# A change to a kernel

A Trainium2 kernel in Tile for eight cores. Each change is traced through the code before it is run; then its result is given, and at the end why.

## The inputs

From the reference program:

~~~python
kernel_name = 'mk_macaron_d1_jaxref_r8_3621d6'
_drawn_inputs = setup_float32
def setup_float32(seed: int=0):
    np.random.seed(seed)
    _w = jnp.asarray
    def _L0_attn_setup():
        import jax, jax.numpy as jnp
        import numpy as np
        B, N, DE, H, DH = (2, 128, 128, 16, 64)
        DK = H * DH
        MIN_EXP = -30.0
        EPS = 0.0001
        key = jax.random.key(0)
        ks = jax.random.split(key, 8)
        def g(i, shape, sc=1.0):
            return jax.random.normal(ks[i], shape, jnp.float32) * sc
        freqs = 10000.0 ** (-np.arange(DH // 2, dtype=np.float64) / (DH // 2))
        omega = jnp.asarray(np.tile(freqs[None, :], (H, 1)), jnp.float32)
        return {'x': g(0, (B, N, DE)), 'Wq': g(1, (DE, 2 * DK), 1.0 / np.sqrt(DE)), 'Wk': g(2, (DE, 2 * DK), 1.0 / np.sqrt(DE)), 'Wv': g(3, (DE, 2 * DK), 1.0 / np.sqrt(DE)), 'Wo': g(4, (2 * DK, DE), 1.0 / np.sqrt(2 * DK)), 'omega': omega, 'mu_raw': g(5, (H,)) - 2.0, 'sigma_raw': g(6, (H,)), 'eta_raw': jnp.ones((H,), jnp.float32), 'gamma_raw': jnp.ones((H,), jnp.float32), 'tau': jnp.ones((H,), jnp.float32), 'nu_raw': jnp.ones((H,), jnp.float32) * 4.0}
    _L0_attn_in = _L0_attn_setup()
    def _L0_ffn_setup():
        import jax, jax.numpy as jnp
        import numpy as np
        B, S, D = (4, 256, 128)
        E, K = (8, 2)
        H = 176
        key = jax.random.key(0)
        kx, kr, k1, k2, k3 = jax.random.split(key, 5)
        s = 0.02
        return {'x': jax.random.normal(kx, (B, S, D), dtype=jnp.float32), 'w_router': jax.random.normal(kr, (E, D), dtype=jnp.float32) * s, 'w1': jax.random.normal(k1, (E, D, H), dtype=jnp.float32) * s, 'w2': jax.random.normal(k2, (E, H, D), dtype=jnp.float32) * s, 'w3': jax.random.normal(k3, (E, D, H), dtype=jnp.float32) * s}
    _L0_ffn_in = _L0_ffn_setup()
    _d = {'L0_attn_x': _L0_attn_in['x'], 'L0_attn_Wq': _L0_attn_in['Wq'], 'L0_attn_Wk': _L0_attn_in['Wk'], 'L0_attn_Wv': _L0_attn_in['Wv'], 'L0_attn_Wo': _L0_attn_in['Wo'], 'L0_attn_omega': _L0_attn_in['omega'], 'L0_attn_mu_raw': _L0_attn_in['mu_raw'], 'L0_attn_sigma_raw': _L0_attn_in['sigma_raw'], 'L0_attn_eta_raw': _L0_attn_in['eta_raw'], 'L0_attn_gamma_raw': _L0_attn_in['gamma_raw'], 'L0_attn_tau': _L0_attn_in['tau'], 'L0_attn_nu_raw': _L0_attn_in['nu_raw'], 'L0_ffn_w_router': _L0_ffn_in['w_router'], 'L0_ffn_w1': _L0_ffn_in['w1'], 'L0_ffn_w2': _L0_ffn_in['w2'], 'L0_ffn_w3': _L0_ffn_in['w3']}
    _x0 = _d['L0_attn_x']
    _d['L0_attn_x'] = jax.random.normal(jax.random.fold_in(jax.random.key(0), 1), (8, 512, 128), dtype=_x0.dtype)
    del _x0
    return _d
def setup_float32(seed=0):
    import zlib
    import numpy as np
    out = dict(_drawn_inputs(seed))
    spreads = {'L0_attn_eta_raw': (1.0, 0.6),
     'L0_attn_gamma_raw': (1.0, 0.6),
     'L0_attn_tau': (1.0, 0.2),
     'L0_attn_nu_raw': (4.0, 0.6)}
    factors = {'L0_ffn_w_router': 8.0, 'L0_ffn_w1': 8.0, 'L0_ffn_w2': 8.0, 'L0_ffn_w3': 8.0}
    for name, (base, spread) in spreads.items():
        noise = np.random.default_rng([zlib.crc32(name.encode()), seed]).standard_normal(out[name].shape)
        drawn = base * np.exp(spread * noise) if base else spread * noise
        out[name] = jnp.asarray(drawn.astype(out[name].dtype))
    for name, factor in factors.items():
        out[name] = (out[name] * factor).astype(out[name].dtype)
    return out
def setup_inputs():
    return {k: jnp.asarray(v).astype(jnp.bfloat16) for k, v in setup_float32(0).items()}
~~~

## The kernel

This version passes the check below.

~~~python
import math
import concourse.bass as bass
import concourse.tile as tile
from concourse import mybir
A = mybir.ActivationFunctionType
O = mybir.AluOpType
F32, BF, F32R, I32 = mybir.dt.float32, mybir.dt.bfloat16, mybir.dt.float32r, mybir.dt.int32
GROUPS = [list(range(8))]
C8 = ("core_a", "core_b", "hbm")
NG = 4
MAGIC = 12582912.0
TWO_PI = 2.0 * math.pi
PI_HI = 6.28125
PI_LO = TWO_PI - PI_HI
def input_shard_spec():
    spec = {"L0_attn_x": (None, C8, None), "L0_attn_omega": (C8, None)}
    for n in ("mu_raw", "sigma_raw", "eta_raw", "gamma_raw", "tau", "nu_raw"):
        spec["L0_attn_" + n] = (C8,)
    return spec
def kernel(tc, ins, outs):
    nc = tc.nc
    V, S, P, T = nc.vector, nc.scalar, nc.gpsimd, nc.tensor
    out = outs[0]
    x = ins["L0_attn_x"]
    from contextlib import ExitStack
    EN = mybir.EngineType
    ACT, PE_, DVE_, POOL_ = EN.Activation, EN.PE, EN.DVE, EN.Pool
    with ExitStack() as es:
        es.enter_context(tc.manual_schedule(engines={ACT, PE_, DVE_, POOL_}))
        cst = es.enter_context(tc.tile_pool(name="cst", bufs=1))
        wk = es.enter_context(tc.tile_pool(name="wk", bufs=2))
        wk1 = es.enter_context(tc.tile_pool(name="wk1", bufs=1))
        wk3 = es.enter_context(tc.tile_pool(name="wk3", bufs=3))
        px = es.enter_context(tc.tile_pool(name="px", bufs=3, space=bass.MemoryType.PSUM))
        pt = es.enter_context(tc.tile_pool(name="pt", bufs=2, space=bass.MemoryType.PSUM))
        pm = es.enter_context(tc.tile_pool(name="pm", bufs=2, space=bass.MemoryType.PSUM))
        py = es.enter_context(tc.tile_pool(name="py", bufs=1, space=bass.MemoryType.PSUM))
        def mmt(shape, dtype=F32):
            return pm.tile(shape, dtype, name="mm", tag="mm")
        xb = cst.tile([128, NG, 128], BF, name="xb")
        w1 = cst.tile([128, 8, 176], BF, name="w1")
        w3 = cst.tile([128, 8, 176], BF, name="w3")
        w2 = cst.tile([128, 11, 128], BF, name="w2")
        prm = cst.tile([128, 6, 2], BF, name="prm")
        omrow = cst.tile([1, 2, 2, 32], BF, name="omrow")
        wr_b = cst.tile([8, 128], BF, name="wr_b")
        wq = cst.tile([128, 2, 128], BF, name="wq")
        wkk = cst.tile([128, 2, 128], BF, name="wkk")
        wv = cst.tile([128, 2, 128], BF, name="wv")
        wo = cst.tile([128, 2, 128], BF, name="wo")
        nc.sync.dma_start(out=xb[:], in_=x[:, :, :].rearrange("(g b) f d -> g (b f) d", g=NG).rearrange("g p d -> p g d"))
        nc.scalar.dma_start(out=wr_b[:], in_=ins["L0_ffn_w_router"][:, :])
        names = ("mu_raw", "sigma_raw", "eta_raw", "gamma_raw", "nu_raw", "tau")
        def load_param(eng, k):
            eng.dma_start(out=prm[:, k, :], in_=ins["L0_attn_" + names[k]][:].unsqueeze(0).to_broadcast([128, 2]))
        nc.sync.dma_start(out=w1[:], in_=ins["L0_ffn_w1"][:, :, :].rearrange("e d h -> d e h"))
        nc.scalar.dma_start(out=w3[:], in_=ins["L0_ffn_w3"][:, :, :].rearrange("e d h -> d e h"))
        om_d = ins["L0_attn_omega"]
        nc.sync.dma_start(out=omrow[:], in_=om_d[:, :].unsqueeze(0).unsqueeze(2).to_broadcast([1, 2, 2, 32]))
        load_param(nc.sync, 5)
        nc.sync.dma_start(out=w2[:], in_=ins["L0_ffn_w2"][:, :, :].rearrange("e h d -> (e h) d").rearrange("(c p) d -> p c d", p=128))
        pid = nc.sync.partition_id()
        for t, n in ((wq, "Wq"), (wkk, "Wk"), (wv, "Wv")):
            nc.sync.dma_start(out=t[:], in_=ins["L0_attn_" + n][:, :].rearrange("d (c k) -> d c k", c=2)[:, :, bass.ds(pid * 128, 128)])
        nc.sync.dma_start(out=wo[:], in_=ins["L0_attn_Wo"][:, :].rearrange("(c k) d -> k c d", c=2)[bass.ds(pid * 128, 128), :, :])
        S.preload_act_table_set("natural_log_exp_and_others")
        identf = cst.tile([128, 128], F32, name="identf")
        identb = cst.tile([128, 128], BF, name="identb")
        load_param(nc.gpsimd, 0)
        load_param(nc.gpsimd, 1)
        P.memset(identf[:], 0.0)
        P.affine_select(out=identf[:], in_=identf[:], pattern=[[-1, 128]], compare_op=O.not_equal, fill=1.0, base=0, channel_multiplier=1)
        for k in range(2, 5):
            load_param(nc.gpsimd, k)
        iot = wk.tile([128, 512], I32, name="iot", tag="L")
        sgn = cst.tile([128, 1], F32, name="sgn")
        V.memset(sgn[:], 1.0)
        for h in range(2):
            V.memset(sgn[64 * h + 32 : 64 * h + 64, :], -1.0)
        io = wk.tile([128, 2, 512], I32, name="io", tag="L")
        sel = cst.tile([128, 2, 2], BF, name="sel")
        V.memset(sel[:], 0.0)
        for h in range(2):
            V.memset(sel[64 * h : 64 * h + 64, 0, h : h + 1], 1.0)
            V.memset(sel[64 * h : 64 * h + 64, 1, h : h + 1], 0.25)
        mhalf = cst.tile([128, 1], F32, name="mhalf")
        V.memset(mhalf[:], -0.5)
        ebase = cst.tile([128, 1], F32, name="ebase")
        V.memset(ebase[:], math.e)
        halfpi = cst.tile([128, 1], F32, name="halfpi")
        V.memset(halfpi[:], math.pi / 2)
        onesb = cst.tile([128, 128], BF, name="onesb")
        V.memset(onesb[:], 1.0)
        cen = cst.tile([128, 128], BF, name="cen")
        V.tensor_copy(identb[:], identf[:])
        V.tensor_scalar(cen[:], identf[:], -1.0 / 128.0, None, O.add)
        AX = mybir.AxisListType.X
        def layernorm(srcs, dsts):
            n = len(srcs)
            st = wk.tile([128, 4, 6], F32, name="ln_st")
            mv = wk.tile([128, 4, 2], F32, name="ln_mv")
            rs = wk.tile([128, 4], F32, name="ln_rs")
            for k in range(n):
                V.bn_stats(out=st[:, k, :], in_=srcs[k])
            for k in range(n):
                V.bn_aggr(out=mv[:, k, :], in_=st[:, k, :])
            V.tensor_scalar(rs[:, 0:n], mv[:, 0:n, 1], 1e-5, None, O.add)
            yield
            P.tensor_tensor(out=rs[:, 0:n], in0=rs[:, 0:n], in1=mhalf[:].to_broadcast([128, n]), op=O.pow)
            yield
            for k in range(n):
                V.tensor_scalar(dsts[k], srcs[k], mv[:, k, 0:1], rs[:, k : k + 1], O.subtract, O.mult)
            yield
        def ffn_route(srcs, xTb, gt, pool_exp):
            n = len(srcs)
            xn = wk1.tile([128, 4, 128], F32, name="f_xn")
            yield from layernorm(srcs, [xn[:, k, :] for k in range(n)])
            pT = mmt([128, n, 128])
            for k in range(n):
                T.transpose(pT[:, k, :], xn[:, k, :], identf[:])
            xTf = wk1.tile([128, 4, 128], F32, name="f_xTf")
            yield
            V.tensor_copy(xTf[:, 0:n, :], pT[:])
            if pool_exp:
                V.tensor_copy(xTb, xTf[:, 0:n, :])
            else:
                S.copy(xTb, pT[:])
            yield
            pl = mmt([128, n, 8])
            for k in range(n):
                T.matmul(pl[:, k, :], xTf[:, k, :], wrT[:])
            lg = wk.tile([128, 4, 8], F32, name="f_lg")[:, 0:n, :]
            V.tensor_copy(lg, pl[:])
            yield
            top = wk.tile([128, 4, 8], F32, name="f_top")
            for k in range(n):
                V.max(top[:, k, :], lg[:, k, :])
            ex = wk.tile([128, 4, 8], F32, name="f_ex")[:, 0:n, :]
            df = wk.tile([128, 4, 8], F32, name="f_df")[:, 0:n, :]
            sm = wk.tile([128, 4], F32, name="f_sm")[:, 0:n]
            V.tensor_tensor(out=df, in0=lg, in1=top[:, 0:n, 0:1].to_broadcast([128, n, 8]), op=O.subtract)
            if pool_exp:
                P.tensor_tensor(out=ex, in0=ebase[:].unsqueeze(2).to_broadcast([128, n, 8]), in1=df, op=O.pow)
            else:
                S.activation(ex, df, A.Exp)
            V.tensor_tensor(out=gt, in0=lg, in1=top[:, 0:n, 1:2].to_broadcast([128, n, 8]), op=O.is_ge)
            yield
            V.reduce_sum(out=sm, in_=ex, axis=AX)
            V.tensor_tensor(out=gt, in0=gt, in1=ex, op=O.mult)
            V.reciprocal(sm, sm)
            V.tensor_scalar(sm, sm, 0.5, None, O.mult)
            V.tensor_tensor(out=gt, in0=gt, in1=sm.unsqueeze(2).to_broadcast([128, n, 8]), op=O.mult)
            yield
        TSETS = ((0, 2), (2, 5), (5, 8), (8, 11))
        def ffn_experts(n, xTb, gt, wa, wb, finish, po, first=True, scl=None, lag=3):
            hg = wk.tile([128, 4, 1408], BF, name="f_hg", tag="DG")
            late1, late2 = [], []
            def tr(k, c):
                lo, hi = TSETS[c]
                ph = mmt([128, hi - lo, 128], BF)
                for j in range(lo, hi):
                    T.transpose(ph[:, j - lo, :], hg[:, k, 128 * j : 128 * j + 128], identb[:])
                hT = wk3.tile([128, 3, 128], BF, name="f_hT", bufs=5)
                if (scl is None and (k + c) % 4 != 3) or (scl is not None and (k < n - 1 or c == 0)):
                    S.copy(hT[:, 0 : hi - lo, :], ph[:])
                else:
                    V.tensor_copy(hT[:, 0 : hi - lo, :], ph[:])
                late2.append((k, c, hT))
            def w2mm(k, c, hT):
                lo, hi = TSETS[c]
                for j in range(lo, hi):
                    T.matmul(po[:, k, :], hT[:, j - lo, :], w2[:, j, :], start=(first and k == 0 and j == 0), stop=(k == n - 1 and j == 10), skip_group_check=True)
                if c == 3:
                    finish(k, po[:, k, :])
            def pgate(c, k):
                pg = pt.tile([128, 352], F32, name="pg", tag="pp")
                T.matmul(pg[:], xTb[:, k, :], wa[:, 2 * c : 2 * c + 2, :].rearrange("p e h -> p (e h)"))
                sg = wk3.tile([128, 352], F32, name="f_sg")
                S.activation(sg[:], pg[:], A.Silu, scale=1.0 if scl is None else scl[:, k : k + 1])
                return sg
            items = [(c, k) for c in range(4) for k in range(n)] if scl is None else [(c, k) for k in range(n) for c in range(4)]
            nxt = pgate(*items[0])
            for i, (c, k) in enumerate(items):
                if True:
                    sg = nxt
                    if i + 1 < len(items):
                        nxt = pgate(*items[i + 1])
                    pu = px.tile([128, 352], F32, name="pu", tag="xp")
                    T.matmul(pu[:], xTb[:, k, :], wb[:, 2 * c : 2 * c + 2, :].rearrange("p e h -> p (e h)"))
                    for e in range(2):
                        V.scalar_tensor_tensor(
                            out=hg[:, k, 352 * c + 176 * e : 352 * c + 176 * e + 176],
                            in0=pu[:, 176 * e : 176 * e + 176],
                            scalar=gt[:, k, 2 * c + e : 2 * c + e + 1],
                            in1=sg[:, 176 * e : 176 * e + 176],
                            op0=O.mult,
                            op1=O.mult,
                        )
                    late1.append((k, c))
                    if len(late1) > lag:
                        tr(*late1.pop(0))
                    if late2 and late2[0][1] == 0 and k < n - 1 and scl is not None and len(late2) < 4:
                        pass
                    else:
                        while len(late2) > 2:
                            w2mm(*late2.pop(0))
                    yield
            while late1:
                tr(*late1.pop(0))
                if len(late2) > 1:
                    w2mm(*late2.pop(0))
                yield
            while late2:
                w2mm(*late2.pop(0))
            yield
        def run(gen):
            for _ in gen:
                pass
        def exchange(dst, src, **pat):
            with tc.collective(replica_groups=GROUPS, shared_outs=[dst], sems=1) as cc:
                inc = cc.remote_dma_broadcast_einops(dst, src, remote_sem=cc.sems[0], **pat)
                cc.wait_inc(cc.sems[0], inc, acquire=[dst])
        dtf = cst.tile([128, 2, 512], F32, name="dtf")
        xTb1 = cst.tile([128, NG, 128], F32R, name="xTb1")
        gt1 = cst.tile([128, NG, 8], F32, name="gt1")
        x1 = cst.tile([128, NG, 128], F32, name="x1")
        wr_ = wk.tile([128, 2, 8, 176], F32R, name="w13r", tag="DG")
        CS = cst.tile([128, 2, 512], BF, name="CS")
        ang = wk1.tile([128, 512], F32, name="ang", tag="M1")
        rn = wk1.tile([128, 512], F32, name="rn", tag="M2")
        mv1 = cst.tile([128, 4, 2], F32, name="mv1")
        rs1 = cst.tile([128, 4], F32, name="rs1")
        st = wk.tile([128, 4, 6], F32, name="ln_st")
        pT = mmt([128, NG, 128], BF)
        for g in range(NG):
            T.transpose(pT[:, g, :], xb[:, g, :], identb[:])
        xTr = wk1.tile([128, NG, 128], BF, name="xTr", tag="SQ")
        S.copy(xTr[:], pT[:])
        ps = mmt([128, 8], BF)
        T.transpose(ps[:], wr_b[:], identb[0:8, 0:8])
        for g in range(NG):
            V.bn_stats(out=st[:, g, :], in_=xb[:, g, :])
        wrT_b = cst.tile([128, 8], BF, name="wrT_b")
        V.tensor_copy(wrT_b[:], ps[:])
        wrT = cst.tile([128, 8], F32, name="wrT")
        for g in range(NG):
            V.bn_aggr(out=mv1[:, g, :], in_=st[:, g, :])
        V.tensor_scalar(rs1[:], mv1[:, :, 1], 1e-5, None, O.add)
        P.tensor_tensor(out=rs1[:], in0=rs1[:], in1=mhalf[:].to_broadcast([128, 4]), op=O.pow)
        P.iota(iot[:], pattern=[[1, 512]], base=0, channel_multiplier=0)
        pc = px.tile([128, 512], F32, name="pc", tag="xp")
        T.matmul(pc[:], cen[:], xTr[:].rearrange("p g t -> p (g t)"))
        pl = pt.tile([128, NG + 1, 8], F32, name="pl", tag="pp")
        T.matmul(pl[:, NG, :], onesb[:], wrT_b[:])
        for g in range(NG):
            T.matmul(pl[:, g, :], xTr[:, g, :], wrT_b[:])
        warm = px.tile([128, 512], F32, name="warm", tag="xp")
        for _ in range(5):
            T.matmul(warm[:], identb[:], xTr[:].rearrange("p g t -> p (g t)"))
        pom = mmt([128, 1])
        T.matmul(pom[:], omrow[:].rearrange("o h s d -> o (h s d)"), onesb[0:1, 0:1])
        em = cst.tile([128, 2], F32, name="em")
        ab = cst.tile([128, 4, 2], F32, name="ab")
        S.copy(xTb1[:].rearrange("p g t -> p (g t)"), pc[:])
        for c in range(4):
            P.tensor_copy(wr_[:, 1, 2 * c : 2 * c + 2], w3[:, 2 * c : 2 * c + 2])
        S.activation(em[:], prm[:, 0, :], A.Exp, scale=-1.0)
        S.copy(wr_[:, 0, 0:2], w1[:, 0:2])
        lg = wk.tile([128, 4, 8], F32, name="f_lg")
        top = wk.tile([128, 4, 8], F32, name="f_top")
        ex = wk.tile([128, 4, 8], F32, name="f_ex")
        df = wk.tile([128, 4, 8], F32, name="f_df")
        sm1 = wk.tile([128, 4], F32, name="f_sm")
        B8 = [128, 4, 8]
        V.tensor_tensor(out=lg[:], in0=mv1[:, :, 0:1].to_broadcast(B8), in1=pl[:, NG : NG + 1, :].to_broadcast(B8), op=O.mult)
        V.tensor_tensor(out=lg[:], in0=pl[:, 0:NG, :], in1=lg[:], op=O.subtract)
        for g in range(NG):
            V.max(top[:, g, :], lg[:, g, :])
        V.tensor_tensor(out=df[:], in0=lg[:], in1=top[:, :, 0:1].to_broadcast(B8), op=O.subtract)
        V.tensor_tensor(out=df[:], in0=df[:], in1=rs1[:].unsqueeze(2).to_broadcast(B8), op=O.mult)
        S.activation(ex[:], df[:], A.Exp)
        S.preload_act_table_set("silu_and_others")
        V.tensor_copy(wr_[:, 0, 2:4], w1[:, 2:4])
        V.tensor_tensor(out=gt1[:], in0=lg[:], in1=top[:, :, 1:2].to_broadcast(B8), op=O.is_ge)
        V.reduce_sum(out=sm1[:], in_=ex[:], axis=AX)
        V.tensor_tensor(out=gt1[:], in0=gt1[:], in1=ex[:], op=O.mult)
        V.reciprocal(sm1[:], sm1[:])
        V.scalar_tensor_tensor(out=sm1[:], in0=sm1[:], scalar=0.5, in1=rs1[:], op0=O.mult, op1=O.mult)
        V.tensor_tensor(out=gt1[:], in0=gt1[:], in1=sm1[:].unsqueeze(2).to_broadcast(B8), op=O.mult)
        V.tensor_copy(wr_[:, 0, 4:6], w1[:, 4:6])
        V.tensor_copy(wr_[:, 0, 6:8], w1[:, 6:8])
        om = cst.tile([128, 1], F32, name="om")
        V.tensor_tensor(out=om[:], in0=pom[:], in1=sgn[:], op=O.mult)
        V.tensor_scalar(ang[:], iot[:], om[:], None, O.mult)
        V.tensor_scalar(rn[:], ang[:], 1.0 / TWO_PI, MAGIC, O.mult, O.add)
        P.iota(io[:, 0, :], pattern=[[-1, 512]], base=384, channel_multiplier=1)
        P.iota(io[:, 1, :], pattern=[[1, 512]], base=0, channel_multiplier=-1)
        P.tensor_copy(wrT[:], wrT_b[:])
        mu = cst.tile([128, 2], F32, name="mu")
        nmu = cst.tile([128, 2], F32, name="nmu")
        sp = cst.tile([128, 4, 2], F32, name="sp")
        mask = cst.tile([128, 128], F32, name="mask")
        P.memset(mask[:], 0.0)
        P.affine_select(out=mask[:], in_=mask[:], pattern=[[-1, 128]], compare_op=O.is_ge, fill=-1e20, base=0, channel_multiplier=1)
        P.tensor_scalar(dtf[:], io[:], 0.0, None, O.max)
        def gathered(k):
            return (xT0[:, k] if k < 2 else xT1[:, k - 2]).rearrange("p r f -> p (r f)")
        xT0 = cst.tile([128, 2, 8, 64], BF, name="xT0")
        xT1 = cst.tile([128, 6, 8, 64], BF, name="xT1")
        st1 = cst.tile([128, 4, 6], F32, name="st1")
        mvs = cst.tile([128, 4, 2], F32, name="mvs")
        rss = cst.tile([128, 4], F32, name="rss")
        def share(g0, g1, dst):
            n = g1 - g0
            for k in range(g0, g1):
                V.bn_aggr(out=mvs[:, k, :], in_=st1[:, k, :])
            V.tensor_scalar(rss[:, g0:g1], mvs[:, g0:g1, 1], 1e-5, None, O.add)
            P.tensor_tensor(out=rss[:, g0:g1], in0=rss[:, g0:g1], in1=mhalf[:].to_broadcast([128, n]), op=O.pow)
            yield
            xn = wk.tile([128, 3, 128], BF, name="a_xn")
            for k in range(n):
                V.tensor_scalar(xn[:, k, :], x1[:, g0 + k, :], mvs[:, g0 + k, 0:1], rss[:, g0 + k : g0 + k + 1], O.subtract, O.mult)
            yield
            pT = mmt([128, n, 128], BF)
            for k in range(n):
                T.transpose(pT[:, k, :], xn[:, k, :], identb[:])
            mine = cst.tile([128, 2 * n, 64], BF, name=f"mine{g0}")
            V.tensor_copy(mine[:].rearrange("p b f -> p (b f)"), pT[:].rearrange("p n t -> p (n t)"))
            exchange(dst[:], mine[:], repeat="R p b f -> S p b R f")
        def finish1(k, po):
            V.tensor_tensor(out=x1[:, k, :], in0=po, in1=xb[:, k, :], op=O.add)
            V.bn_stats(out=st1[:, k, :], in_=x1[:, k, :])
        share0 = share(0, 1, xT0)
        share1 = share(1, 4, xT1)
        e1 = ffn_experts(NG, xTb1, gt1, wr_[:, 0], wr_[:, 1], finish1, py.tile([128, 4, 128], F32, name="po", tag="yp"), scl=rs1)
        rmu = cst.tile([128, 2], F32, name="rmu")
        nA = cst.tile([128, 2], F32, name="nA")
        AB = cst.tile([128, 2], F32, name="AB")
        ncoef = cst.tile([128, 2], F32, name="ncoef")
        cz = cst.tile([128, 2], F32, name="cz")
        rc = cst.tile([128, 2], F32, name="rc")
        rc32 = cst.tile([128, 2], F32, name="rc32")
        nrc = cst.tile([128, 2], F32, name="nrc")
        chain = iter((
            lambda: V.tensor_scalar(em[:], em[:], 1.0, None, O.add),
            lambda: V.reciprocal(mu[:], em[:]),
            lambda: V.tensor_scalar(mu[:], mu[:], 1e-4, None, O.add),
            lambda: V.tensor_scalar(nmu[:], mu[:], -1.0, None, O.mult),
            lambda: V.reciprocal(rmu[:], mu[:]),
            lambda: V.tensor_scalar(rmu[:], rmu[:], -0.5, None, O.mult),
            lambda: V.tensor_scalar(sp[:], prm[:, 1:5, :], 0.0, None, O.max),
        ))
        def step1(n):
            for _ in range(n):
                next(e1)
                next(chain, lambda: None)()
        cls, tmp = {}, {}
        def tables_a(h, j):
            hs = slice(h, h + 1)
            if j == 0:
                cls[h] = wk.tile([128, 2, 512], F32, name="cl", tag=("RO", "cl")[h])
            P.tensor_scalar(cls[h][:, j, :], dtf[:, j, :], nmu[:, hs], -30.0, O.mult, O.max)
        step1(2)
        V.tensor_scalar(rn[:], rn[:], -MAGIC, None, O.add)
        step1(2)
        V.scalar_tensor_tensor(out=ang[:], in0=rn[:], scalar=-PI_HI, in1=ang[:], op0=O.mult, op1=O.add)
        step1(1)
        tables_a(0, 0)
        step1(1)
        V.scalar_tensor_tensor(out=ang[:], in0=rn[:], scalar=-PI_LO, in1=ang[:], op0=O.mult, op1=O.add)
        step1(2)
        V.tensor_scalar(ang[:], ang[:], 3.1415925, -3.1415925, O.min, O.max)
        step1(1)
        next(share0)
        tables_a(0, 1)
        tables_a(1, 0)
        tables_a(1, 1)
        step1(1)
        next(share0)
        step1(2)
        run(share0)
        M = cst.tile([128, 256], BF, name="M")
        wvT = cst.tile([128, 2, 128], BF, name="wvT")
        S.activation(CS[:, 1, :], ang[:], A.Sin)
        step1(1)
        psv = mmt([128, 256], BF)
        for c in range(2):
            T.transpose(psv[:, 128 * c : 128 * c + 128], wv[:, c, :], identb[:])
        V.tensor_copy(wvT[:].rearrange("p c d -> p (c d)"), psv[:])
        S.activation(ang[:], ang[:], A.Abs)
        step1(1)
        for h in range(2):
            r = slice(64 * h, 64 * h + 64)
            psM = mmt([128, 128])
            for c in range(2):
                T.matmul(psM[:], wvT[r, c, :], wo[r, c, :], start=(c == 0), stop=(c == 1))
            V.tensor_copy(M[:, 128 * h : 128 * h + 128], psM[:])
            if h == 0:
                S.activation(CS[:, 0, :], ang[:], A.Sin, scale=-1.0, bias=halfpi[:])
            step1(1)
        EK = cst.tile([128, 2, 512], F32R, name="EK")
        EI = cst.tile([128, 2, 512], F32R, name="EI")
        RT = cst.tile([128, 2, 512], F32, name="RT")
        RA = cst.tile([128, 2, 512], F32, name="RA")
        TT = cst.tile([128, 2, 512], F32, name="TT")
        def tables_e(h):
            cl = cls[h]
            S.activation(EK[:, h, :], cl[:, 1, :], A.Exp)
            S.activation(EI[:, h, :], cl[:, 0, :], A.Exp, scale=-1.0)
        def tables_c(h):
            hs = slice(h, h + 1)
            cl = cls[h]
            e2 = wk.tile([128, 512], F32, name="e2", tag="G")
            S.activation(e2[:], cl[:, 0, :], A.Exp, scale=2.0)
            lv = wk.tile([128, 512], F32, name="lv", tag="L")
            S.activation(lv[:], e2[:], A.Ln, scale=nA[:, hs], bias=AB[:, hs])
            P.tensor_tensor(out=e2[:], in0=cl[:, 0, :], in1=lv[:], op=O.subtract)
            tmp[h] = (e2, lv)
        def tables_b(h):
            hs = slice(h, h + 1)
            e2, lv = tmp[h]
            S.activation(RT[:, h, :], e2[:], A.Exp, bias=nlnu[:, hs])
            P.tensor_copy(RA[:, h, 0:128], RT[:, h, 384:512])
            P.tensor_copy(RA[:, h, 128:512], RT[:, h, 128:512])
        def tables_d(h):
            hs = slice(h, h + 1)
            e2, lv = tmp[h]
            V.tensor_scalar(TT[:, h, :], lv[:], rc32[:, hs], None, O.mult)
            V.scalar_tensor_tensor(out=TT[:, h, 384:512], in0=mask[:], scalar=nrc[:, hs], in1=TT[:, h, 384:512], op0=O.mult, op1=O.add)
        S.activation(ab[:], prm[:, 1:5, :], A.Abs)
        S.preload_act_table_set("natural_log_exp_and_others")
        nlnu = cst.tile([128, 2], F32, name="nlnu")
        OFF = [0, 1024, 128, 512]
        NU = 16
        B = {}
        U = {}
        f4 = "p c j t -> p (c j) t"
        class Batch:
            pass
        def proj(b, k):
            if k == 0:
                B[b] = Batch()
                B[b].QK = wk.tile([128, 2, 2, 512], BF, name="QK")
                B[b].p = [None] * 4
            xt = gathered(b)
            j, c = divmod(k, 2)
            B[b].p[k] = mmt([128, 512])
            T.matmul(B[b].p[k][:], (wq, wkk)[j][:, c, :], xt)
        def proj_e(b, k):
            j, c = divmod(k, 2)
            S.activation(B[b].QK[:, c, j, :], B[b].p[k][:], A.Copy, scale=(1.0, -2.0)[j])
        def vproj(b, half):
            if half == 0:
                B[b].Vp = wk3.tile([128, 4, 256], BF, name="Vp", bufs=4)
                B[b].pv = [None, None]
            xt = gathered(b)
            p1 = mmt([128, 512])
            for k in range(2):
                J = 2 * half + k
                T.matmul(p1[:, 256 * k : 256 * k + 256], xt[:, 128 * J : 128 * J + 128], M[:])
            B[b].pv[half] = p1
        def vproj_e(b, half):
            S.copy(B[b].Vp[:, 2 * half : 2 * half + 2, :].rearrange("p j m -> p (j m)"), B[b].pv[half][:])
        def squares(b, k):
            if k == 0:
                B[b].SQ = wk1.tile([128, 2, 2, 512], BF, name="SQ")
            j, c = divmod(k, 2)
            P.tensor_tensor(out=B[b].SQ[:, c, j, :], in0=B[b].QK[:, c, j, :], in1=B[b].QK[:, c, j, :], op=O.mult)
        def norms(b):
            B[b].pn = mmt([128, 2, 4, 2])
            for j in range(2):
                for I in range(4):
                    for c in range(2):
                        T.matmul(B[b].pn[:, j, I, :], B[b].SQ[:, c, j, 128 * I : 128 * I + 128], sel[:, j, :], start=(c == 0), stop=(c == 1))
        def norms_e(b):
            B[b].nrm = wk.tile([128, 2, 4, 2], F32, name="nrm")
            V.tensor_copy(B[b].nrm[:], B[b].pn[:])
        def diag(b, h, j):
            if h == 0 and j == 0:
                B[b].DG = wk.tile([128, 2, 2, 4, 128], F32R, name="DG")
            P.tensor_tensor(
                out=B[b].DG[:, h, j, :, :],
                in0=identf[:].unsqueeze(1).to_broadcast([128, 4, 128]),
                in1=B[b].nrm[:, j, :, h].unsqueeze(2).to_broadcast([128, 4, 128]),
                op=O.mult,
            )
        def rope_mul(b, k):
            m = wk1.tile([128, 2, 2, 512], BF, name=f"M{k + 1}")
            if k == 0:
                B[b].m = []
            B[b].m.append(m)
            V.tensor_tensor(out=m[:].rearrange(f4), in0=B[b].QK[:].rearrange(f4), in1=CS[:, k, :].unsqueeze(1).to_broadcast([128, 4, 512]), op=O.mult)
        def rope_add(b, k):
            if k == 0:
                B[b].RO = wk.tile([128, 2, 2, 512], BF, name="RO")
                V.tensor_tensor(out=B[b].RO[:, 0], in0=B[b].m[0][:, 0], in1=B[b].m[1][:, 1], op=O.subtract)
            else:
                V.tensor_tensor(out=B[b].RO[:, 1], in0=B[b].m[0][:, 1], in1=B[b].m[1][:, 0], op=O.add)
        ROWS = (((0, 2), 0), ((3,), 512), ((1,), 1024))
        def scores(u, between=None):
            b, h = divmod(u, 2)
            RO, DG = B[b].RO, B[b].DG
            hp = slice(64 * h, 64 * h + 64)
            U[u] = Batch()
            U[u].bk = []
            for rows, o0 in ROWS:
                bk = px.tile([128, 512], F32, name="xp", tag="xp")
                w = 0
                for I in rows:
                    n = 128 * (I + 1)
                    X = bk[:, w : w + n]
                    w += n
                    T.matmul(X, DG[:, h, 0, I, :], EI[:, h, 512 - n : 512], start=True, stop=False, skip_group_check=True)
                    for c in range(2):
                        T.matmul(X, RO[hp, c, 0, 128 * I : 128 * I + 128], RO[hp, c, 1, 0:n], start=False, stop=False, skip_group_check=True)
                    for J in range(I + 1):
                        d = I - J
                        T.matmul(X[:, 128 * J : 128 * J + 128], EK[:, h, 128 * d : 128 * d + 128], DG[:, h, 1, J, :], start=False, stop=(J == I), skip_group_check=True)
                U[u].bk.append((bk, w, RA[:, h, :] if len(rows) == 2 else RT[:, h, 512 - w : 512], o0))
                if between is not None and o0 < 1024:
                    between(o0 // 512)
        def maha(u):
            L = U[u].L = wk.tile([128, 1280], F32, name="L")
            for bk, w, tab, o0 in U[u].bk:
                V.scalar_tensor_tensor(out=L[:, o0 : o0 + w], in0=bk[:, 0:w], scalar=0.0, in1=tab, op0=O.max, op1=O.mult)
        def logs(u):
            S.activation(U[u].L[:], U[u].L[:], A.Ln, bias=1.0)
        def logits(u):
            h = u % 2
            L = U[u].L
            U[u].mx = wk.tile([128, 4], F32, name="mx")
            for I in (3, 2, 1, 0):
                n = 128 * (I + 1)
                sl = slice(OFF[I], OFF[I] + n)
                V.tensor_tensor_reduce(out=L[:, sl], in0=L[:, sl], in1=TT[:, h, 512 - n : 512], scale=ncoef[:, h : h + 1], scalar=3.0e38, op0=O.add, op1=O.min, accum_out=U[u].mx[:, I : I + 1])
        def exps(u, rows):
            if rows[0] == 3:
                U[u].Pb = wk.tile([128, 1280], BF, name="Pb")
                U[u].sm = wk.tile([128, 4], F32, name="sm")
            for I in rows:
                n = 128 * (I + 1)
                sl = slice(OFF[I], OFF[I] + n)
                S.activation(U[u].Pb[:, sl], U[u].L[:, sl], A.Exp, bias=U[u].mx[:, I : I + 1], scale=-1.0, accum_out=U[u].sm[:, I : I + 1])
        def recip(u):
            V.reciprocal(U[u].sm[:], U[u].sm[:])
        def diag_r(u):
            U[u].DR = wk.tile([128, 4, 128], BF, name="DR")
            P.tensor_tensor(out=U[u].DR[:], in0=identf[:].unsqueeze(1).to_broadcast([128, 4, 128]), in1=U[u].sm[:].unsqueeze(2).to_broadcast([128, 4, 128]), op=O.mult)
        JS = ((0,), (1, 3), (2,))
        def ptrans(u, k):
            if k == 0:
                U[u].pp, U[u].PT = {}, {}
            pp = U[u].pp[k] = pt.tile([128, 512], F32, name="pp", tag="pp")
            w = 0
            for J in JS[k]:
                for I in range(J, 4):
                    T.matmul(pp[:, w : w + 128], U[u].Pb[:, OFF[I] + 128 * J : OFF[I] + 128 * J + 128], U[u].DR[:, I, :])
                    w += 128
        def ptrans_e(u, k):
            PT = U[u].PT[k] = wk3.tile([128, 512], BF, name="PT", bufs=4)
            w = sum(512 - 128 * J for J in JS[k])
            if k == 2:
                V.tensor_copy(PT[:, 0:w], U[u].pp[k][:, 0:w])
            else:
                S.copy(PT[:, 0:w], U[u].pp[k][:, 0:w])
        def values(u, k):
            b, h = divmod(u, 2)
            if h == 0 and k == 0:
                B[b].yp = py.tile([128, 512], F32, name="yp", tag="yp")
            w = 0
            for J in JS[k]:
                n = 512 - 128 * J
                T.matmul(B[b].yp[:, 128 * J : 512], B[b].Vp[:, J, 128 * h : 128 * h + 128], U[u].PT[k][:, w : w + n], start=(h == 0 and J == 0), stop=(h == 1 and J == 2), skip_group_check=True)
                w += n
        ysrc = {}
        yrcv = [cst.tile([128, 8, 2, 64], BF, name=f"yrcv{g}") for g in range(NG)]
        def y_out(b):
            g, bb = divmod(b, 2)
            if bb == 0:
                ysrc[g] = wk.tile([128, 2, 8, 64], BF, name="ysrc")
            V.tensor_copy(ysrc[g][:, bb, :, :].rearrange("p r f -> p (r f)"), B[b].yp[:])
            if bb == 1:
                exchange(yrcv[g][:], ysrc[g][:], rearrange="R p b S f -> S p R b f")
        x2 = cst.tile([128, NG, 128], F32, name="x2")
        xTb2 = cst.tile([128, NG, 128], BF, name="xTb2")
        gt2 = cst.tile([128, NG, 8], F32, name="gt2")
        ob = cst.tile([128, NG, 128], BF, name="ob")
        def route2(g0, g1, pool_exp):
            for g in range(g0, g1):
                pr = mmt([128, 128])
                for r in range(8):
                    T.matmul(pr[:], yrcv[g][:, r].rearrange("p b f -> p (b f)"), identb[:], start=(r == 0), stop=(r == 7))
                V.tensor_tensor(out=x2[:, g, :], in0=pr[:], in1=x1[:, g, :], op=O.add)
            yield
            yield from ffn_route([x2[:, g, :] for g in range(g0, g1)], xTb2[:, g0:g1, :], gt2[:, g0:g1, :], pool_exp)
        def experts2(g0, g1):
            n = g1 - g0
            og = cst.tile([128, n, 8, 128], BF, name=f"og{g0}")
            def fin(k, po):
                g = g0 + k
                V.tensor_tensor(out=ob[:, g, :], in0=po, in1=x2[:, g, :], op=O.add)
                if k < n - 1:
                    return
                exchange(og[:], ob[:, g0:g1, :], repeat="R p g f -> S p g R f")
                for j in range(n):
                    for bb in range(2):
                        eng = nc.sync if n > 1 or bb == 0 else nc.scalar
                        eng.dma_start(out=out[2 * (g0 + j) + bb, :, :].rearrange("(r f) d -> f r d", f=64), in_=og[64 * bb : 64 * bb + 64, j, :, :])
            yield from ffn_experts(g1 - g0, xTb2[:, g0:g1, :], gt2[:, g0:g1, :], w1, w3, fin, po2[:, g0:g1, :], g0 == 0)
        def filler(n):
            f = pt.tile([128, 512], F32, name="fill", tag="pp")
            for _ in range(n):
                T.matmul(f[:], identb[:], w1[:, 0:3, :].rearrange("p e h -> p (e h)")[:, 0:512])
        def squares_v(b, k):
            if k == 0 and b > 0:
                B[b].SQ = wk1.tile([128, 2, 2, 512], BF, name="SQ")
            j, c = divmod(k, 2)
            V.tensor_tensor(out=B[b].SQ[:, c, j, :], in0=B[b].QK[:, c, j, :], in1=B[b].QK[:, c, j, :], op=O.mult)
        B[0] = Batch()
        B[0].QK = wk.tile([128, 2, 2, 512], BF, name="QK")
        B[0].SQ = wk1.tile([128, 2, 2, 512], BF, name="SQ")
        B[0].p = [px.tile([128, 512], F32, name="p0", tag="xp") if k < 3 else pt.tile([128, 512], F32, name="p0", tag="pp") for k in range(4)]
        for k in range(4):
            T.matmul(B[0].p[k][:], (wq, wkk)[k // 2][:, k % 2, :], gathered(0))
        for k in range(4):
            proj_e(0, k)
        for k in range(2, 4):
            S.activation(B[0].SQ[:, k % 2, 1, :], B[0].p[k][:], A.Square, scale=-2.0)
        S.activation(ab[:], ab[:], A.Exp, scale=-1.0)
        S.activation(ab[:], ab[:], A.Ln, bias=1.0)
        step1(3)
        squares_v(0, 0)
        squares_v(0, 1)
        run(e1)
        next(share1)
        P.tensor_tensor(out=sp[:], in0=sp[:], in1=ab[:], op=O.add)
        P.tensor_tensor(out=nA[:], in0=sp[:, 0, :], in1=rmu[:], op=O.mult)
        P.tensor_tensor(out=AB[:], in0=sp[:, 1, :], in1=sp[:, 2, :], op=O.add)
        P.tensor_tensor(out=AB[:], in0=AB[:], in1=nA[:], op=O.subtract)
        P.tensor_scalar(ncoef[:], sp[:, 3, :], 64.0, 0.5, O.add, O.mult)
        P.tensor_tensor(out=ncoef[:], in0=ncoef[:], in1=prm[:, 5, :], op=O.mult)
        P.tensor_scalar(cz[:], ncoef[:], 0.0, 1e-12, O.is_equal, O.mult)
        P.tensor_tensor(out=ncoef[:], in0=ncoef[:], in1=cz[:], op=O.add)
        S.activation(nlnu[:], sp[:, 3, :], A.Ln)
        tables_c(0)
        filler(7)
        norms(0)
        filler(7)
        m = B[0].m = [wk1.tile([128, 2, 2, 512], BF, name=f"M{t + 1}") for t in range(2)]
        def rope0(t, j):
            V.tensor_tensor(out=m[t][:, :, j, :], in0=B[0].QK[:, :, j, :], in1=CS[:, t, :].unsqueeze(1).to_broadcast([128, 2, 512]), op=O.mult)
        tables_e(0)
        rope0(0, 0)
        rope0(1, 0)
        V.tensor_scalar(nlnu[:], nlnu[:], -1.0, None, O.mult)
        rope0(0, 1)
        norms_e(0)
        diag(0, 0, 0)
        diag(0, 0, 1)
        rope0(1, 1)
        for k in range(2):
            proj(1, k)
            proj_e(1, k)
        tables_b(0)
        rope_add(0, 0)
        rope_add(0, 1)
        next(share1)
        V.reciprocal(rc[:], ncoef[:])
        V.tensor_scalar(rc32[:], rc[:], 32.0, None, O.mult)
        V.tensor_scalar(nrc[:], rc[:], -1.0, None, O.mult)
        filler(4)
        def between0(i):
            if i == 0:
                run(share1)
            else:
                proj(1, 2)
                proj(1, 3)
        diag(0, 1, 0)
        diag(0, 1, 1)
        tables_e(1)
        scores(0, between0)
        proj_e(1, 2)
        proj_e(1, 3)
        tables_c(1)
        tables_d(0)
        squares_v(1, 0)
        squares_v(1, 1)
        maha(0)
        squares_v(1, 2)
        squares_v(1, 3)
        filler(4)
        norms(1)
        tables_b(1)
        norms_e(1)
        tables_d(1)
        logs(0)
        for half in range(2):
            vproj(0, half)
        filler(5)
        scores(1)
        for half in range(2):
            vproj_e(0, half)
        diag(1, 0, 0)
        diag(1, 0, 1)
        rope_mul(1, 0)
        logits(0)
        exps(0, (3, 2, 1, 0))
        rope_mul(1, 1)
        rope_add(1, 0)
        rope_add(1, 1)
        for k in range(4):
            proj(2, k)
            proj_e(2, k)
        filler(2)
        maha(1)
        logs(1)
        scores(2)
        recip(0)
        diag_r(0)
        diag(1, 1, 0)
        diag(1, 1, 1)
        for k in range(4):
            squares_v(2, k)
        logits(1)
        exps(1, (3, 2, 1, 0))
        ptrans(0, 0)
        ptrans_e(0, 0)
        ptrans(0, 1)
        ptrans_e(0, 1)
        norms(2)
        for half in range(2):
            vproj(2, half)
            vproj_e(2, half)
        filler(2)
        maha(2)
        norms_e(2)
        logs(2)
        scores(3)
        ptrans(0, 2)
        recip(1)
        diag_r(1)
        diag(2, 0, 0)
        diag(2, 0, 1)
        rope_mul(2, 0)
        ptrans_e(0, 2)
        rope_mul(2, 1)
        rope_add(2, 0)
        rope_add(2, 1)
        for k in range(4):
            proj(3, k)
            proj_e(3, k)
        for k in range(3):
            squares(3, k)
        vproj(3, 0)
        vproj_e(3, 0)
        for half in range(2):
            vproj(1, half)
            vproj_e(1, half)
        for k in range(3):
            values(0, k)
        vproj(3, 1)
        bg = None
        def advance(gen, n):
            for _ in range(n):
                if next(gen, "end") == "end":
                    return
        for s in range(3, NU + 2):
            even = s % 2 == 0
            qb = (s + 5) // 2 if not even and (s + 5) // 2 < 8 else None
            vb = s // 2 + 2 if even and s // 2 + 2 < 8 else None
            nb = (s + 3) // 2 if not even and (s + 3) // 2 < 8 else None
            db = (s + 1) // 2 if not even and (s + 1) // 2 < 8 else None
            eb = s // 2 + 1 if even and s // 2 + 1 < 8 else None
            new, mid, old = (s if 0 <= s < NU else None), (s - 1 if 1 <= s <= NU else None), (s - 2 if s >= 2 else None)
            if old is not None:
                ptrans(old, 0)
                ptrans_e(old, 0)
                ptrans(old, 1)
                ptrans_e(old, 1)
            if s == NU + 1:
                advance(bg, 1)
            if not even and s // 2 + 2 < 8:
                vproj_e(s // 2 + 2, 1)
            if even and s // 2 + 2 < 8:
                proj_e(s // 2 + 2, 2)
            if new is not None and s > 0:
                maha(new)
            if even and s >= 4:
                y_out(s // 2 - 2)
            if eb is not None:
                diag(eb, 0, 0)
                diag(eb, 0, 1)
            if vb is not None:
                squares(vb, 0)
                squares(vb, 1)
            if nb is not None:
                squares(nb, 3)
            if db is not None:
                diag(db, 1, 0)
                diag(db, 1, 1)
            if new is not None and 0 < s < NU - 1:
                scores(s + 1)
            if mid is not None and mid > 0:
                logits(mid)
                exps(mid, (3, 2, 1, 0))
            if s == NU:
                advance(bg, 2)
            if old is not None:
                ptrans(old, 2)
            if nb is not None:
                rope_mul(nb, 0)
            if eb is not None:
                rope_add(eb, 0)
            if mid is not None:
                recip(mid)
                diag_r(mid)
            if s == NU:
                advance(bg, 2)
            if vb is not None:
                squares(vb, 2)
            if old is not None:
                ptrans_e(old, 2)
            if new is not None and s > 0:
                logs(new)
            if nb is not None:
                norms(nb)
                norms_e(nb)
                rope_mul(nb, 1)
            if eb is not None:
                rope_add(eb, 1)
            if qb is not None:
                proj(qb, 0)
                proj_e(qb, 0)
                proj(qb, 1)
                proj_e(qb, 1)
            elif not even and s < NU:
                filler(2)
            if even and vb is None and s < NU:
                filler(2)
            if vb is not None:
                proj(vb, 3)
                proj_e(vb, 3)
                vproj(vb, 0)
                vproj_e(vb, 0)
            if old is not None:
                values(old, 0)
                values(old, 1)
                values(old, 2)
            if qb is not None:
                proj(qb, 2)
            if vb is not None:
                vproj(vb, 1)
            if s == NU - 1:
                bg = route2(0, 3, False)
        y_out(7)
        run(bg)
        S.preload_act_table_set("silu_and_others")
        po2 = py.tile([128, 4, 128], F32, name="po", tag="yp")
        e012 = experts2(0, 3)
        advance(e012, 3)
        r3 = route2(3, 4, True)
        for _ in range(9):
            advance(r3, 1)
            advance(e012, 1)
        run(r3)
        e3 = experts2(3, 4)
        for _ in range(4):
            advance(e012, 1)
            advance(e3, 1)
        run(e012)
        run(e3)
~~~

## The check

Each version is built for the chip and then run in the instruction-level simulator with its race detector on. The run must end, and the outputs must be finite and agree with the reference within bounds. A version can fail by a data race, a semaphore race, a deadlock, NaN or inf, wrong values, a read of memory that it has not written, or a refusal by the build. The simulator fills memory that was never written with NaN and refuses most reads of bytes that still belong to an earlier tile. Tile gives a tile its slot at its first write; tiles of one tag take their slots in the order in which the code first writes them, while other ready work may be reordered; a deadlock over slots is found when the kernel is built. The race detector takes semaphore waits and drains, with what follows from them, as order. Queue order serves between TensorE's matmuls and transposes, except in the row-tile case below; on another engine it does not order a compute instruction's write after an earlier compute instruction's read, whatever the distance. It also counts as data races, when nothing orders them, two engines on one PSUM bank and 32-partition quadrant, reads included; two matmuls from different row tiles of one tiling mode into one bank and quadrant; and two Pool instructions in which different Q7 cores both read or both write the same 16 partitions, the cores being counted from each operand's start partition. A wait on an engine's compute instruction covers its earlier compute instructions. Most reads of SBUF or PSUM bytes last written under another tensor's name are refused, padding included.

## Change 1, to the kernel above

~~~diff
--- before.py
+++ after.py
@@ -324,6 +324,7 @@
             pT = mmt([128, n, 128], BF)
             for k in range(n):
                 T.transpose(pT[:, k, :], xn[:, k, :], identb[:])
+            yield
             mine = cst.tile([128, 2 * n, 64], BF, name=f"mine{g0}")
             V.tensor_copy(mine[:].rearrange("p b f -> p (b f)"), pT[:].rearrange("p n t -> p (n t)"))
             exchange(dst[:], mine[:], repeat="R p b f -> S p b R f")
@@ -414,8 +415,10 @@
             S.activation(e2[:], cl[:, 0, :], A.Exp, scale=2.0)
             lv = wk.tile([128, 512], F32, name="lv", tag="L")
             S.activation(lv[:], e2[:], A.Ln, scale=nA[:, hs], bias=AB[:, hs])
-            P.tensor_tensor(out=e2[:], in0=cl[:, 0, :], in1=lv[:], op=O.subtract)
             tmp[h] = (e2, lv)
+        def tables_s(h):
+            e2, lv = tmp[h]
+            P.tensor_tensor(out=e2[:], in0=cls[h][:, 0, :], in1=lv[:], op=O.subtract)
         def tables_b(h):
             hs = slice(h, h + 1)
             e2, lv = tmp[h]
@@ -652,12 +655,13 @@
         tables_e(0)
         rope0(0, 0)
         rope0(1, 0)
-        V.tensor_scalar(nlnu[:], nlnu[:], -1.0, None, O.mult)
-        rope0(0, 1)
         norms_e(0)
         diag(0, 0, 0)
         diag(0, 0, 1)
+        tables_s(0)
+        rope0(0, 1)
         rope0(1, 1)
+        V.tensor_scalar(nlnu[:], nlnu[:], -1.0, None, O.mult)
         for k in range(2):
             proj(1, k)
             proj_e(1, k)
@@ -671,7 +675,7 @@
         filler(4)
         def between0(i):
             if i == 0:
-                run(share1)
+                next(share1)
             else:
                 proj(1, 2)
                 proj(1, 3)
@@ -679,85 +683,98 @@
         diag(0, 1, 1)
         tables_e(1)
         scores(0, between0)
+        tables_c(1)
+        tables_s(1)
         proj_e(1, 2)
         proj_e(1, 3)
-        tables_c(1)
+        tables_b(1)
         tables_d(0)
         squares_v(1, 0)
         squares_v(1, 1)
+        run(share1)
         maha(0)
         squares_v(1, 2)
         squares_v(1, 3)
-        filler(4)
-        norms(1)
-        tables_b(1)
-        norms_e(1)
-        tables_d(1)
         logs(0)
-        for half in range(2):
-            vproj(0, half)
-        filler(5)
-        scores(1)
+        filler(3)
+        def between1(i):
+            if i == 0:
+                norms(1)
+            else:
+                vproj(0, 0)
+        scores(1, between1)
+        vproj(0, 1)
         for half in range(2):
             vproj_e(0, half)
+        rope_mul(1, 0)
+        norms_e(1)
         diag(1, 0, 0)
         diag(1, 0, 1)
-        rope_mul(1, 0)
-        logits(0)
-        exps(0, (3, 2, 1, 0))
         rope_mul(1, 1)
         rope_add(1, 0)
         rope_add(1, 1)
+        diag(1, 1, 0)
+        diag(1, 1, 1)
+        maha(1)
         for k in range(4):
             proj(2, k)
             proj_e(2, k)
-        filler(2)
-        maha(1)
         logs(1)
-        scores(2)
+        def between2(i):
+            vproj(2, i)
+        scores(2, between2)
+        logits(0)
+        exps(0, (3, 2, 1, 0))
+        tables_d(1)
+        for k in range(2):
+            squares(2, k)
+        for k in range(2, 4):
+            squares_v(2, k)
         recip(0)
         diag_r(0)
-        diag(1, 1, 0)
-        diag(1, 1, 1)
-        for k in range(4):
-            squares_v(2, k)
-        logits(1)
-        exps(1, (3, 2, 1, 0))
-        ptrans(0, 0)
-        ptrans_e(0, 0)
-        ptrans(0, 1)
-        ptrans_e(0, 1)
+        for half in range(2):
+            vproj_e(2, half)
         norms(2)
-        for half in range(2):
-            vproj(2, half)
-            vproj_e(2, half)
-        filler(2)
         maha(2)
         norms_e(2)
         logs(2)
-        scores(3)
-        ptrans(0, 2)
-        recip(1)
-        diag_r(1)
+        ptrans(0, 0)
+        ptrans(0, 1)
+        for k in range(2):
+            proj(3, k)
+        def between3(i):
+            if i == 0:
+                ptrans(0, 2)
+            else:
+                proj(3, 2)
+                proj(3, 3)
         diag(2, 0, 0)
         diag(2, 0, 1)
+        scores(3, between3)
+        ptrans_e(0, 0)
+        ptrans_e(0, 1)
+        logits(1)
+        for k in range(2):
+            proj_e(3, k)
+        exps(1, (3, 2, 1, 0))
+        for k in range(2, 4):
+            proj_e(3, k)
         rope_mul(2, 0)
         ptrans_e(0, 2)
         rope_mul(2, 1)
+        recip(1)
+        diag_r(1)
         rope_add(2, 0)
         rope_add(2, 1)
-        for k in range(4):
-            proj(3, k)
-            proj_e(3, k)
         for k in range(3):
             squares(3, k)
+        for k in range(3):
+            values(0, k)
         vproj(3, 0)
         vproj_e(3, 0)
         for half in range(2):
             vproj(1, half)
             vproj_e(1, half)
-        for k in range(3):
-            values(0, k)
         vproj(3, 1)
         bg = None
         def advance(gen, n):
~~~

### Trace

1. The hunks in order.
 - `share` gains a `yield` after its transposes into an `mm` PSUM tile (tag bufs 2). The copy to `mine` and the exchange move to a later resumption.
 - `tables_c` loses its Pool subtract, which becomes `tables_s(h)`. It touches `e2` (tag G) and `lv` (tag L).
 - The prologue moves `norms_e(0)`, `diag(0, …)`, `tables_s(0)` and the negation of `nlnu`.
 - `between0` now does `next(share1)`, and `run(share1)` comes after `squares_v(1, 1)`.
 - `tables_c(1)`, `tables_s(1)` and `tables_b(1)` move up. `tables_d(1)` moves down, past `maha(1)`, `scores(2)` and `exps(0, …)`.
 - `norms(1)`, `vproj(0, 0)`, `vproj(2, i)`, `ptrans(0, 2)` and `proj(3, 2..3)` go between the score banks (tags mm, pp, xp).
 - `logits(0)`, `exps(0)`, `squares`, `proj(3, …)` and `values(0, k)` are reordered, and some fillers go.

2. Is the extra `yield` consumed everywhere? `share0` is driven by `next`, `next`, then `run(share0)`, so `run` takes both the transposes and the copy. `share1` gets `next` after `run(e1)`, `next` after `rope_add(0, 1)`, `next` inside `between0(0)` (transposes), then `run`. Every part runs, and `xT1` is filled before `proj(2, k)` reads `gathered(2)`.

3. Do the `mm` slots stall for ever around `scores(0, between0)`? In order, the tiles are: `norms(0)` (a), `proj(1,0)` (b), `proj(1,1)` (c), share1's `pT` (d), `proj(1,2)` (e), `proj(1,3)` (f).
 - d takes b's release, which is `proj_e(1,0)`, issued earlier. e takes c's.
 - f needs the end of d or of e (`proj_e(1, 2)` on Scalar, which needs neither f nor the third score bank); d's is the Vector copy to `mine` after `squares_v(1, 1)`.
 - In front of that copy Vector has `tables_d(0)` (needs `lv` of h=0, `rc32`, `mask`) and two squares (QK of `proj_e(1,0)` and `proj_e(1,1)`). None of them needs f or the third score bank.
 So PE waits for a time and goes on. No cycle here.

4. Who orders the moved subtract? `tables_s(0)` comes after `tables_c(0)`, which fills `tmp[0]`, and before `tables_b(0)`, which reads `e2`. `tables_s(1)` follows `tables_c(1)` and precedes `tables_b(1)`. The operands are all SBUF, legal on Pool, and the dependencies are tracked by tile. The negation of `nlnu` is still issued before `tables_b(0)`, which reads it as bias.

5. The tag L lifetimes now matter, because `tables_d(1)` moved. The writers of tag L in pool `wk` (bufs=2) are: `iot` and `io` with `tag="L"`, `lv` with `tag="L"` for h=0 and h=1, and `L = U[u].L = wk.tile([128, 1280], F32, name="L")` for each unit. That last call gives no tag. Is its tag really L? A default tag comes from the name, and both the variable and `name` read L. The code leans on the same convention elsewhere, with `tag="SQ"` for `xTr` against `name="SQ"` and `tag="RO"` for `cl` against `name="RO"`. So the list shares two slots.

6. First writes in code order:
 - `iot` in slot 0 and `io` in slot 1.
 - lv0 (`tables_c(0)`) after `iot` has been read by `ang`.
 - lv1 (`tables_c(1)`) after `io` has been read by `dtf`.
 - L0 (`maha(0)`) after lv0 is finished.
 - L1 (`maha(1)`) after another slot frees.
 lv0's readers are `tables_s(0)` and `tables_d(0)`, the latter `V.tensor_scalar(TT[:, h, :], lv[:], rc32[:, hs], None, O.mult)`. Both are issued before `maha(0)`, so L0 gets its slot.

7. What holds the two slots at `maha(1)`? One is L0: `logs(0)` was issued, but `logits(0)` and `exps(0, …)` now come after `scores(2, between2)`, hence after `maha(1)`. The other is lv1: `tables_s(1)` has been issued, but `tables_d(1)` reads `lv` of h=1 and stands after `exps(0, …)`. Both tiles still have readers to come.

8. Can another engine free one? Freeing lv1 needs Vector's `tables_d(1)`. Freeing L0 needs Vector's `logits(0)` and then Scalar's `exps(0)`. Both Vector instructions stand behind `maha(1)` on Vector, whose first `scalar_tensor_tensor` writes L1 and needs a slot. The kernel enters `tc.manual_schedule(engines={ACT, PE_, DVE_, POOL_})`, so Vector's order is the written one, and the Trainium skill gives its queue as strict FIFO. `maha(1)` waits for a slot that only instructions behind it on its own queue can release.

9. Would a reorder undo this? In the earlier order both `tables_d(1)` and `exps(0, …)` preceded `maha(1)`, so both slots were released in time. Now neither does. Only a scheduler that moved Vector work across the written order would escape, and DVE is in the manual set.

10. The remaining places, briefly.
 - `between1`: `norms(1)` and `vproj(0, 0)` take the `mm` slots of `proj(1, 2)` and `proj(1, 3)`, whose evacuations are already issued. `vproj(0, 1)` then waits for `vproj_e(0, 0)` on Scalar or for `norms_e(1)` on Vector, behind `rope_mul(1, 0)`, which needs QK, CS and the one `M1` slot, whose readers in `rope_add(0, …)` are already issued. It closes.
 - `between2`: `vproj(2, 0)` and `vproj(2, 1)` follow `proj_e(2, 2)` and `proj_e(2, 3)`; `norms(2)` follows `vproj_e(2, …)`. It closes.
 - `between3`: `ptrans(0, 2)` is a third `pp` tile over two slots and needs `ptrans_e(0, 0)` on Scalar. That is issued after `scores(3)`, but nothing in front of it on Scalar needs the rest of `scores(3)`: `logs(2)` rests on `maha(2)`. `proj(3, 2)` and `proj(3, 3)` similarly wait for `proj_e(3, 0)` and `proj_e(3, 1)`, which stand before and after `exps(1)` only in part: both precede it. It closes.
 - QK, DG and Vp: QK of batch 2 replaces batch 0's after its ropes; DG of batch 2 replaces batch 0's after `scores(1)`; Vp has four slots for batches 0, 2, 3, 1.

11. Weighing: the data-order and PSUM questions close. The slot cycle of steps 7 and 8 depends on no timing: two live tiles fill tag L while Vector asks for a third ahead of the instructions that release either. The forecast is a deadlock over slots, found when the kernel is built.

Verdict before the run: it deadlocks (chance of passing: 5 in 100).

### Result

The version deadlocked.

~~~text
concourse.bass_interp.DeadlockException: Deadlock detected!
Tile L_874 (needed by I-875, InstTensorScalarPtr from kernel.py::528) is waiting for a slot of tag 'L' (without tag= or offset=, a tile's tag is its name) of pool 'wk' (bufs=2); all of that tag's slots are held by L_798, lv_779.
Tile xp_892 (needed by I-893, InstMatmult from kernel.py::516) is waiting for a slot of tag 'xp' (without tag= or offset=, a tile's tag is its name) of pool 'px' (bufs=3); all of that tag's slots are held by xp_809, xp_837, xp_849.
If the tiles on a line above must be live at the same time, raise bufs= for their tag or give some of them another tag.
Core 0, ins I-876, InstTensorScalarPtr from kernel.py::528 deadlocked waiting for instruction I-875, InstTensorScalarPtr from kernel.py::528 to start in instruction I-876
Core 0, ins I-877, InstTensorScalarPtr from kernel.py::528 deadlocked waiting for instruction I-876, InstTensorScalarPtr from kernel.py::528 to start in instruction I-877
Core 0, ins I-891, InstActivation from kernel.py::530 deadlocked waiting for instruction I-875, InstTensorScalarPtr from kernel.py::528 to complete in instruction I-891
Core 0, ins I-891, InstActivation from kernel.py::530 deadlocked waiting for instruction I-877, InstTensorScalarPtr from kernel.py::528 to complete in instruction I-891
Core 0, ins I-894, InstMatmult from kernel.py::518 deadlocked waiting for instruction I-893, InstMatmult from kernel.py::516 to start in instruction I-894
Core 0, ins I-895, InstMatmult from kernel.py::518 deadlocked waiting for instruction I-894, InstMatmult from kernel.py::518 to start in instruction I-895
Core 0, ins I-896, InstMatmult from kernel.py::521 deadlocked waiting for instruction I-895, InstMatmult from kernel.py::518 to start in instruction I-896
Core 0, ins I-897, InstMatmult from kernel.py::516 deadlocked waiting for instruction I-896, InstMatmult from kernel.py::521 to start in instruction I-897
[cut]
~~~

## Trying a fix

Steps 7 and 8 found this fault: L_874 is the tile of maha(1), first written by I-875, and its two slots are held by L_798 of unit 0 and lv_779, still owed to tables_d(1). xp_892 of scores(2) only follows. Moving tables_d(1) before maha(1) frees lv.

~~~diff
--- before.py
+++ after.py
@@ -716,4 +716,5 @@
         diag(1, 1, 0)
         diag(1, 1, 1)
+        tables_d(1)
         maha(1)
         for k in range(4):
@@ -726,5 +727,4 @@
         logits(0)
         exps(0, (3, 2, 1, 0))
-        tables_d(1)
         for k in range(2):
             squares(2, k)
~~~

Both readers of the second lv, tables_s(1) and tables_d(1), now precede maha(1), so its L tile can take that slot. The next, in maha(2), takes unit 0's after exps(0), which stands earlier. TT of h=1 is ready before logits(1), and no tile is added. The waits for mm, pp, xp and SQ slots recount without a cycle. A race that the deadlock hid in the reordered prologue or share1 remains the main risk. Chance of passing: 87 in 100.

The patched version passed the check.

The run confirms that the Vector order was the fault and that no second one lay behind it; the patched version was not run on a chip. The patch cures the fault. It gives up only the late place of `tables_d(1)` behind `exps(0, …)`, and keeps the rest of the change. Moving `logits(0)` and `exps(0, …)` back before `maha(1)` is the other place, not tested, and would take back more.

## Why change 1 failed

The deciding rule is that tiles of one tag share `bufs` slots, and that a tile's tag is its name where neither `tag=` nor `offset=` is given; the code's names and the message show it. `tc.manual_schedule` then keeps Vector's written order, so a first write cannot wait for a release queued behind it. In the starting kernel `tables_d(1)` and `exps(0, …)` preceded `maha(1)`, and both slots came free in time.

On a chip. The build stops while the instructions are being ordered, so no program exists and nothing reaches a chip.

The trace in hindsight. Steps 5 to 8 decided it and hold: tag sharing, first-write order, the two holders and Vector's written order. Step 5 left the untagged `L` resting on the naming convention; the message confirms that, without `tag=` or `offset=`, a tile's tag is its name. The patched version keeps the moved `yield`, `tables_s` and the between-callbacks, so the closings of steps 2 to 4 and 10 are borne out by the check as well.

To carry over. When a change moves a reader of a tile behind a later first write of the same tag, list every tile of that tag, including those tagged only by name. Then ask which releases must wait for that write, for example because a reader is queued behind it on a manually ordered engine or because a reader on another engine needs such an instruction, as `exps(0, …)` needs `logits(0)`. If the tiles so held fill all `bufs` slots, the order deadlocks; a live tile whose remaining readers can run without the write only delays it.
